# A change to a kernel

A Trainium2 kernel in raw Bass. Each change is traced through the code before it is run; then its result is given, and at the end why.

## The inputs

From the reference program:

~~~python
kernel_name = 'mk_seq_postln_d1_jaxref_r8_44db34'
~~~

The reference program's inputs, by name, type and shape:

~~~text
L0_attn_hidden_states: float32 [2, 1024, 512]
L0_attn_up_w: float32 [128, 512]
L0_attn_gate_w: float32 [128, 512]
L0_attn_local_point: float32 [128]
L0_attn_local_approx_output: float32 [512, 128]
L0_attn_fuse_weight: float32 [512, 128, 6]
L0_attn_discount_factor: float32 [6]
L0_attn_ffn_gate_w: float32 [1248, 512]
L0_attn_ffn_up_w: float32 [1248, 512]
L0_attn_ffn_down_w: float32 [512, 1248]
L0_ffn_c1_w: float32 [16, 512]
L0_ffn_c2_w: float32 [1792, 16]
L0_ffn_w1: float32 [1792, 512]
L0_ffn_w2t: float32 [1792, 512]
~~~

## The kernel

This version passes the check below. Parts that the changes do not touch are left out, as marked.

~~~python
from contextlib import ExitStack
import concourse.bass as bass
from concourse import mybir
F32 = mybir.dt.float32
F16 = mybir.dt.float16
BF16 = mybir.dt.bfloat16
I32 = mybir.dt.int32
U8 = mybir.dt.uint8
ALU = mybir.AluOpType
ACT = mybir.ActivationFunctionType
AX = mybir.AxisListType
P = 128
TOKENS, H, S, G = 2048, 512, 128, 6
F1, F2, RANK, SPARSITY = 1248, 1792, 16, 32
THD, EPS = 2.5, 1e-5
KC = H // P
GT = 512
GROUPS = TOKENS // GT
TPG = GT // P
# ... lines 20 to 23 left out
BLOCKS = F2 // SPARSITY
# ... lines 25 to 27 left out
PB = PICK_COLS // SPARSITY
BPC = P // SPARSITY
# ... lines 30 to 36 left out
TERMS = G + 1
RING = 3
XT_AT = W2_AT
FUSE_AT = XT_AT + 2 * KC * GT
UG_AT = FUSE_AT + (TERMS + 1) * H
TERM_AT = UG_AT + KC * 2 * S
THIRD_XT_AT = TERM_AT + TERMS * GT
assert THIRD_XT_AT + KC * GT <= W1_AT - W1_SLOT
TOP = 13
# ... lines 46 to 52 stand in the diff
SPREAD_TILES = GROUPS * TPG
HT = GT // 2
KH = KC // 2
# ... lines 56 to 68 left out
class Steps:
    def __init__(self, engine, sem):
        self.engine, self.sem, self.n = engine, sem, 0
    def did(self, instruction):
        instruction.then_inc(self.sem, 1)
# ... lines 74 to 80 stand in the diff
            return ctx.enter_context(nc.sbuf_tensor(name, shape, dt))
        def sem(name):
            return ctx.enter_context(nc.semaphore(name))
        big = sb("big", [P, 2 * BIG_WORDS], F16)
        big16, big32 = big[:, :], big[:, :].bitcast(F32)
        rows = sb("rows", [P, GROUPS * TPG, H], F32)
        xs = sb("xs", [P, GROUPS * 2 * KC * GT], F16)
        work = sb("work", [P, 2 * 3072], F16)
        work32 = work[:, :].bitcast(F32)
        c2_stack = sb("c2_stack", [P, F2], BF16)
# ... lines 91 to 98 stand in the diff
        parts = sb("parts", [P, 16], BF16)
        ident16 = sb("ident16", [P, P], BF16)
        first_sums = sb("first_sums", [P, 3 * 2 * 3 * BLK], F16)
        c2_later, c2_last = [const_sb[:, i:i + 1] for i in (2, 3)]
        c1_hi_part, c1_lo_part = [c1_parts[:, :].rearrange("p (k a r) -> p k a r", k=KC, a=2)[:, :, a, :] for a in range(2)]
# ... lines 104 to 109 stand in the diff
        w2_part_max = sc[:, 0:5]
        x_quarter = sc[:, 8:12]
        ug_exp, ug_scale, ug_inv, last_inv = [sc[:, i:i + 1] for i in (12, 13, 14, 4)]
# ... lines 113 to 117 left out
        factor = sc[:, 53:53 + G]
# ... lines 119 to 124 left out
        f_part, f_max, f_exp, f_scale, f_inv = small[:, 4:8], small[:, 27:28], small[:, 28:29], small[:, 29:30], small[:, 30:31]
        fuse_scale = small[:, 31:31 + TERMS]
        u_max, d_max, d_two, k_two, factor_max, silu_first = [small[:, i:i + 1] for i in range(38, 44)]
# ... lines 128 to 130 left out
        fuse_raw = [words(FUSE_AT + (m + 1) * H, H) for m in range(TERMS)]
        ug = words(UG_AT, KC * 2 * S)
        def fuse_part(m, part):
            at = 2 * (FUSE_AT + m * H) + part * H
            return big16[:, at:at + H]
        def term_part(m, part, a=0, n=GT):
            at = 2 * (TERM_AT + m * GT) + part * GT + a
            return big16[:, at:at + n]
        term = [work32[:, i * GT:(i + 1) * GT] for i in range(RING)]
        delta_size = work32[:, RING * GT:(RING + 1) * GT]
# ... lines 141 to 148 left out
        def x_part16(g, part, kc, a=0, n=GT):
            return xs[:, bass.ds(g * (2 * KC * GT) + ((part * KC + kc) * GT + a), n)]
        act32 = [work32[:, j * GT:(j + 1) * GT] for j in range(2)]
        def act_part(pair, j, part, a=0, n=GT):
# ... lines 153 to 198 left out
        def late_part(u, j, part, a=0, n=GT):
            at = 2 * AUX_AT + (u - LATE) * (4 * GT) + (2 * j + part) * GT + a
            return big16[:, at:at + n]
        spread_rows = nc.dram_tensor("spread_rows", [BLOCKS, SPREAD_TILES * P], F16).ap()
        def bank(name):
            return ctx.enter_context(nc.psum_tensor(name, [P, 512], F32))
        pa, pb, pick_a, pick_b = bank("pa"), bank("pb"), bank("pick_a"), bank("pick_b")
        acc = [bank(f"acc{t}") for t in range(TPG)]
        pick_bank = [pick_a, pick_b]
# ... lines 208 to 214 stand in the diff
        w1_in = [sem("w1_in0"), sem("w1_in1")]
        w2_in = [sem(f"w2_in{i}") for i in range(5)]
        out_done = sem("out_done")
# ... lines 218 to 221 left out
        term_used, delta_sized = sem("term_used"), sem("delta_sized")
# ... lines 223 to 230 left out
        factor_ready, fuse_hi, u_copied, xhi_ready = sem("factor_ready"), sem("fuse_hi"), sem("u_copied"), sem("xhi_ready")
        term_hi, c2_cast = sem("term_hi"), sem("c2_cast")
        ug_scaled, ug_hi, ug_lo, last_ready = sem("ug_scaled"), sem("ug_hi"), sem("ug_lo"), sem("last_ready")
        point_negated, warm_ready, ident_ready = sem("point_negated"), sem("warm_ready"), sem("ident_ready")
        sum_copied = sem("sum_copied")
        silu_ready, act_hi = sem("silu_ready"), sem("act_hi")
        w1_hi, w2_hi = sem("w1_hi"), sem("w2_hi")
        x1_hi, c1_hi = sem("x1_hi"), sem("c1_hi")
        gate_scaled = sem("gate_scaled")
        act_lo, peak_ready, term_lo = sem("act_lo"), sem("peak_ready"), sem("term_lo")
        first_lo = sem("first_lo")
        fuse_lo = sem("fuse_lo")
        vstep = sem("vstep")
        delta_ready, terms_ready, banks_added = sem("delta_ready"), sem("terms_ready"), sem("banks_added")
        term_scaled, fuse_scaled, c2_rest = sem("term_scaled"), sem("fuse_scaled"), sem("c2_rest")
        max_part, x_scaled, w_scaled, xlo_ready = sem("max_part"), sem("x_scaled"), sem("w_scaled"), sem("xlo_ready")
        w1_lo, w2_lo, swiglu_ready = sem("w1_lo"), sem("w2_lo"), sem("swiglu_ready")
# ... lines 248 to 250 left out
        f_scaled, t_scaled = sem("f_scaled"), sem("t_scaled")
# ... lines 252 to 263 left out
        FUSE_LOADS = ((0, 2), (2, 4), (4, 6), (6, TERMS))
        def u_bank(g):
            return (pa, pick_a)[g % 2]
        def delta_bank(g):
            return (pb, pick_b)[g % 2]
        block = ctx.enter_context(nc.Block())
        @block.sync
        def _(sp):
            def load_first(kc):
                sp.dma_start(xt[0][:, kc * GT:(kc + 1) * GT], x_t[:, kc, 0:GT]).then_inc(xt_in[0][kc], 16)
            def load_xt(g, pieces=range(KC)):
                for kc in pieces:
                    sp.dma_start(xt[g % 3][:, kc * GT:(kc + 1) * GT], x_t[:, kc, g * GT:(g + 1) * GT]).then_inc(xt_in[g][kc], 16)
# ... lines 277 to 292 stand in the diff
            half = C1 // 2 * W1_SLOT
            def load_w1(i):
                sp.dma_start(w1_raw[:, i * half:(i + 1) * half], w1_all[:, i * half:(i + 1) * half]).then_inc(w1_in[i], 16)
            load_w1(0)
            sp.wait_ge(xlo_ready, 1)
            load_xt(3)
            load_w1(1)
            sp.wait_ge(taylor_ready, GROUPS * TPG)
            for i, (c0, c1) in enumerate(W2_PIECES):
                if c0 == 8:
                    sp.wait_ge(xlo_ready, GROUPS)
                if c1 == C2:
                    sp.wait_ge(w1_lo, 3 * C1)
                sp.dma_start(w2_raw[:, c0 * W2_SLOT:c1 * W2_SLOT], w2_all[:, c0 * W2_SLOT:c1 * W2_SLOT]).then_inc(w2_in[i], 16)
            sp.sem_inc(x1t_ready, 1)
            def turn_winner(i):
                sp.wait_ge(winner_ready, i + 1)
                if i:
                    sp.wait_ge(spread_out, 16 * i)
                sp.dma_start(turned, winner[:, (i % 2) * P:(i % 2 + 1) * P], transpose=True).then_inc(winner_turned, 16)
                sp.wait_ge(winner_turned, 16 * (i + 1))
                sp.dma_start(spread_rows[:, i * P:(i + 1) * P], turned[0:BLOCKS, :]).then_inc(spread_out, 16)
            def turn_z(i):
                sp.wait_ge(z_cut, i + 1)
                sp.dma_start(z_stack, z_split, transpose=True).then_inc(z_turned, 16)
            def turn_x1(i):
                g, t = i // TPG, i % TPG
                sp.wait_ge(x1_lo, i + 1)
                for part in range(2):
                    at = (g * 2 + part) * KC * GT
                    dst = xs[:, at:at + KC * GT].rearrange("p (k t) -> p k t", k=KC)[:, :, t * P:(t + 1) * P]
                    sp.dma_start(dst, x1_part[part], transpose=True).then_inc(x1_turned, 16)
            def x1_arrived(i):
                sp.wait_ge(x1_turned, 32 * (i + 1))
                sp.sem_inc(x1t_ready, 1)
# ... lines 328 to 334 left out
            def load_spread(g, h, blocks=range(BPC)):
                at, (c0, c1) = 2 * SPREAD_AT[h], SPREAD_HALVES[h]
                sp.wait_ge(spread_out, 16 * TPG * (g + 1))
                dst = big16[:, at:at + (c1 - c0) * GT].rearrange("p (c t) -> p c t", c=c1 - c0)
                src = spread_rows[:, g * TPG * P:(g + 1) * TPG * P].rearrange("(c b) t -> b c t", b=BPC)
                for b in blocks:
                    sp.dma_start(dst[b * SPARSITY:(b + 1) * SPARSITY, :, :],
                                 src[b:b + 1, c0:c1, :].broadcast_to([SPARSITY, c1 - c0, GT])).then_inc(spread_in[g][h], 16)
            def store_rows(g):
                sp.wait_ge(rows_out, TPG * (g + 1))
# ... lines 345 to 351 left out
            sp.wait_ge(gate_ready, LAST * C1 + 7)
# ... lines 353 to 356 left out
            sp.wait_ge(gate_ready, LAST * C1 + 9)
# ... lines 358 to 361 left out
            def load_next(g, h):
                sp.wait_ge(pb_masked, (g - 1) * U2 + SPREAD_HALVES[h][1] // 2)
# ... lines 364 to 386 left out
            for t in range(TPG):
                tile = (GROUPS - 1) * TPG + t
                if t < TPG - 1:
                    sp.wait_ge(rows_out, tile + 1)
                else:
                    sp.wait_ge(last_row_out, 1)
                sp.dma_start(out[tile * P:(tile + 1) * P, :], rows[:, tile, :]).then_inc(out_done, 16)
            sp.wait_ge(out_done, 16 * (GROUPS - 1 + TPG))
        @block.tensor
        def _(pe):
# ... lines 397 to 422 left out
            def peaks(i, parts, dst):
                pe.wait_ge(max_part, PEAK_PARTS[i])
                if i == 0:
                    pe.wait_ge(ident_ready, 1)
# ... lines 427 to 429 left out
            def group_peaks(g, m):
                if g == 0 and m == 5:
                    return
                elif g == 0 and m is None:
                    pe.wait_ge(terms_ready, G)
# ... lines 435 to 437 left out
                elif g and m == (0, 3, 4, 4)[g]:
                    pe.wait_ge(terms_ready, min(g + 1, GROUPS - 1) * G)
# ... lines 440 to 445 left out
            def up_and_delta(g):
                pe.wait_ge(terms_ready, (g - 1) * G)
                products = ((u_bank(g), 0, u_ready), (delta_bank(g), S, delta_pre_ready))
                for i, (dst, col, done) in enumerate(products if g != 2 else products[::-1]):
# ... lines 450 to 454 left out
                    for kc in range(KC):
                        if i == 0:
                            pe.wait_ge(xt_in[g][kc], 16)
                        mm = nc.tensor.matmul(dst[:, :], ug_v[:, kc, col:col + S], xt[g % 3][:, kc * GT:(kc + 1) * GT],
                                              start=(kc == 0), stop=(kc == KC - 1))
                    mm.then_inc(done, 1)
            def last_products():
                g = GROUPS - 1
                pe.wait_ge(terms_ready, (g - 1) * G)
# ... lines 464 to 466 left out
                for dst, col, done in ((delta_bank(g), S, delta_pre_ready), (u_bank(g), 0, u_ready)):
                    for kc in range(KC):
                        for wp, xp in ((0, 0), (0, 1), (1, 0)):
                            at = kc * 2 * S + col
                            mm = nc.tensor.matmul(dst[:, :], ug_part(wp)[:, at:at + S], x_part16(g, xp, kc),
# ... lines 472 to 477 stand in the diff
                        pe.wait_ge(fuse_lo, m + 1)
# ... lines 479 to 485 stand in the diff
                            mm.then_inc(taylor_ready, 1)
                        if g == 0 and m == G and t == 1:
                            group_peaks(0, None)
                    if m < G:
                        mm.then_inc(term_used, 1)
                    group_peaks(g, m)
            def both_products(g, order):
                for part, kc in order:
                    dst, col, done = ((delta_bank(g), S, delta_pre_ready), (u_bank(g), 0, u_ready))[part]
                    if part == 0:
                        if g == 0:
                            pe.wait_ge(ug_in[kc], 16)
                        pe.wait_ge(xt_in[g][kc], 16)
                    mm = nc.tensor.matmul(dst[:, :], ug_v[:, kc, col:col + S], xt[g % 3][:, kc * GT:(kc + 1) * GT],
# ... lines 500 to 506 stand in the diff
            for _ in range(WARM):
                nc.tensor.matmul(acc[0][:, :], warm[:, 0:P], warm, start=True, stop=True)
            both_products(0, [(part, kc) for kc in range(KC) for part in range(2)])
            for g in range(GROUPS):
                if g == 0:
                    both_products(1, [(part, kc) for kc in range(KC) for part in range(2)])
# ... lines 513 to 517 left out
            def z_product(tile, g, t, dst):
                def part(at):
# ... lines 520 to 524 left out
                    for kc in range((at - KC // 2) * 2, (at - KC // 2) * 2 + 2):
                        for xp in range(2):
                            n = (2 - xp) * RANK
                            mm = nc.tensor.matmul(dst[:, 0:n], x_part16(g, xp, kc, t * P, P),
                                                  c1_parts[:, kc * 2 * RANK:kc * 2 * RANK + n],
                                                  start=(kc == 0 and xp == 0), stop=(kc == KC - 1 and xp == 1))
# ... lines 531 to 605 left out
            def second2(g, u, kind, after_first):
                before = g * U2 + u - 1
                for j in range(2):
                    c = (u - 1) * 2 + j if kind != "last" else C2 - 2 + j
                    if j == 0 and before in LOW_BY_DVE:
                        pe.wait_ge(first_lo, LOW_BY_DVE.index(before) + 1)
# ... lines 612 to 701 left out
            for t in range(2):
                second_tile(3, t, acc[t][:, :])
            unit2(3, 5, "none")
            second_tile(3, 2, acc[2][:, :])
# ... lines 706 to 708 left out
            for t in range(2):
                for u in (4, 5):
                    second_tile(u, t, acc[t][:, :])
            for t in range(2):
                second_tile(6, t, acc[t][:, :], done=True)
            for u in (4, 5, 6):
                second_tile(u, 2, acc[2][:, :], done=(u == U2 - 1))
            for h, bank in enumerate(last_halves):
                for u in (4, 5, 6):
                    second_tile(u, TPG - 1, bank, h * HALF, HALF, u == U2 - 1)
        @block.scalar
# ... lines 720 to 729 stand in the diff
                act.activation(fuse_part(m, 0), fuse_raw[m], ACT.Copy, scale=fuse_scale[:, m:m + 1]).then_inc(fuse_hi, 1)
            def x_hi(g, i):
                act.wait_ge(x_scaled, min(g + 1, GROUPS - 1))
                act.activation(xs[:, bass.ds(g * (2 * KC * GT), KC * GT)], xt[i], ACT.Copy,
                               scale=x_scale[:, bass.ds(g, 1)]).then_inc(xhi_ready, 1)
            def make_delta(g):
                act.wait_ge(delta_pre_ready, g + 1)
                if g == 0:
                    act.wait_ge(point_negated, 1)
                else:
                    act.wait_ge(terms_ready, g * G)
# ... lines 741 to 748 stand in the diff
                    act.wait_ge(taylor_ready, g * TPG + t + 1)
                    act.activation(rows[:, g * TPG + t, :], acc[t][:, :], ACT.Copy, scale=t_inv[:, g:g + 1]).then_inc(sum_copied, 1)
            def terms_high(g):
                act.wait_ge(u_ready, g + 1)
                act.wait_ge(term_scaled, g + 1)
                if g:
                    act.wait_ge(term_lo, g * TERMS + 1 - RING)
                act.activation(term[g * TERMS % RING], u_bank(g)[:, :], ACT.Copy, scale=t_in[:, g:g + 1]).then_inc(u_copied, 1)
                for m in range(TERMS):
                    n = g * TERMS + m
                    if m:
                        act.wait_ge(terms_ready, g * G + m)
                    else:
                        act.wait_ge(u_copied, g + 1)
                    if g and m < G:
                        act.wait_ge(term_used, (g - 1) * G + m + 1)
                    elif g:
                        act.wait_ge(taylor_ready, g * TPG)
                    act.activation(term_part(m, 0), term[n % RING], ACT.Copy).then_inc(term_hi, 1)
                    if g == 0 and m < G:
# ... lines 769 to 771 left out
                    if g == 1 and m == 1:
                        act.wait_ge(ug_scaled, 1)
                        act.activation(ug_part(0), ug, ACT.Copy, scale=ug_scale).then_inc(ug_hi, 1)
                    if g == 2 and m == 2:
                        x_hi(1, 1)
                    if g == 2 and m == 5:
                        act.wait_ge(c2_rest, 1)
                        act.activation(c2_round, c2_raw, ACT.Copy).then_inc(c2_cast, 1)
# ... lines 780 to 783 left out
            def w1_high(d0, d1):
                for d in range(d0, d1):
                    s = C1 - 1 - d
                    for k in range(3):
                        if d:
                            act.wait_ge(w1_lo, 3 * (d - 1) + k + 1)
# ... lines 790 to 797 stand in the diff
            make_delta(1)
            copy_sums(0)
            terms_high(1)
            make_delta(2)
            act.wait_ge(c1_scaled, 1)
            act.activation(c1_hi_part, c1_raw, ACT.Copy, scale=c1_scale).then_inc(c1_hi, 1)
            act.wait_ge(c2_in, 16)
            act.activation(c2_round, c2_raw, ACT.Copy).then_inc(c2_cast, 1)
# ... lines 806 to 812 left out
            act.activation(silu_first, disc_sb[:, 0:1], ACT.Silu)
            act.wait_ge(gate_scaled, 1)
            def swiglu(g, u, start=False, tile=None, slots=None):
                pair = g * U1 + u
                for j in range(2):
# ... lines 818 to 821 left out
                    act.activation(act32[j], pa[:, :], ACT.Silu, scale=gate_out[:, bass.ds(g, 1)]).then_inc(silu_ready, 1)
# ... lines 823 to 825 left out
                    act.activation(act_part(pair, j, 0), act32[j], ACT.Copy).then_inc(act_hi, 1)
# ... lines 827 to 830 left out
            def x1_high(tile):
                act.wait_ge(x1_ready, tile + 1)
                act.wait_ge(x1t_ready, tile + 1)
                act.activation(x1_part[0], rows[:, bass.ds(tile, 1), :].rearrange("p a m -> p (a m)"), ACT.Copy,
                               scale=X1_SCALE).then_inc(x1_hi, 1)
            def w2_high(c0, c1):
                act.wait_ge(w_scaled, 2)
                for c in range(c0, c1):
                    for k in range(2):
                        act.wait_ge(w2_lo, c * 2 + (k + 1))
                        act.activation(w2_part(c, k, 0)(0, H), big32[:, bass.ds(c * W2_SLOT + (W2_AT + W2_SHIFT + k * H), H)],
                                       ACT.Copy, scale=w_scale[:, 1:2]).then_inc(w2_hi, 1)
# ... lines 843 to 860 left out
            def sums_high(i):
                kind, at, *k = SUM_JOBS[i]
                act.wait_ge(quad_ready, i + 1)
                if kind == "w":
                    act.activation(w_sum_block(at, SLOT_S3, 0), quad[:, 0:BLK], ACT.Copy)
                    act.activation(w_trio(at, 0), quad[:, BLK:QUAD], ACT.Copy).then_inc(sums_hi, 1)
                else:
                    act.activation(x_sums(at, k[0], 0), quad[:, :], ACT.Copy).then_inc(sums_hi, 1)
# ... lines 869 to 879 left out
            def take_products(n):
# ... lines 881 to 883 left out
                act.activation(p1_and_57[:, 0:HT], pa[:, HT:GT], ACT.Copy).then_inc(p1_taken, 1)
# ... lines 885 to 887 left out
                act.activation(p57_kept, pb[:, :], ACT.Copy).then_inc(p57_taken, 1)
# ... lines 889 to 891 left out
                act.activation(q_kept, pa[:, HT:GT], ACT.Copy).then_inc(q_taken, 1)
            def hidden(g, u):
# ... lines 894 to 901 left out
                for j in range(2):
# ... lines 903 to 905 left out
                    act.activation(late_part(u, j, 0) if late else act_part(GROUPS * U1 + unit, j, 0), act32[j], ACT.Relu,
                                   scale=HID_SCALE)
                    act.activation(act32[j], act32[j], ACT.Relu, scale=HID_SCALE).then_inc(act_hi, 1)
# ... lines 909 to 911 left out
            def scale_row(t):
                tile = (GROUPS - 1) * TPG + t
                act.activation(rows[:, tile, :], rows[:, tile, :], ACT.Identity, bias=row_shift[:, t:t + 1],
                               scale=y[:, t:t + 1]).then_inc(rows_out, 1)
# ... lines 916 to 918 left out
            act.activation(c1_inv, const_sb[:, 4:5], ACT.Sqrt, scale=0.0)
# ... lines 920 to 927 left out
        def _(pool):
            def low(pair, j, n, halves=1):
                pool.wait_ge(act_hi, n + 1)
                nc.gpsimd.tensor_tensor(act_part(pair, j, 1), act32[j], act_part(pair, j, 0), ALU.subtract).then_inc(act_lo, halves)
            def terms_low(g):
                for m in range(0 if g else 1, TERMS):
                    n = g * TERMS + m
                    pool.wait_ge(term_hi, n + 1)
                    nc.gpsimd.tensor_tensor(term_part(m, 1), term[n % RING], term_part(m, 0), ALU.subtract).then_inc(term_lo, 1)
            def add_rows(g):
                pool.wait_ge(sum_copied, (g + 1) * TPG)
                pool.dma_start(rows[:, g * TPG:(g + 1) * TPG, :],
                               x[g * GT:(g + 1) * GT, :].rearrange("(t p) m -> p t m", p=P),
                               accum_op=ALU.add).then_inc(rows_in[g], 16)
# ... lines 942 to 951 left out
            def raise_quad(i):
# ... lines 953 to 979 left out
                if kind == "w":
# ... lines 981 to 986 left out
                    nc.gpsimd.tensor_tensor(blocks[2], blocks[2], blocks[1], ALU.subtract).then_inc(quad_ready, 1)
                else:
# ... lines 989 to 994 left out
                    nc.gpsimd.tensor_tensor(blocks[2], blocks[2], blocks[3], ALU.subtract).then_inc(quad_ready, 1)
            def lower_quad(i):
                kind, at, *k = SUM_JOBS[i]
                pool.wait_ge(sums_hi, i + 1)
                if kind == "w":
                    nc.gpsimd.tensor_tensor(w_sum_block(at, SLOT_S3, 1), quad[:, 0:BLK], w_sum_block(at, SLOT_S3, 0), ALU.subtract)
                    nc.gpsimd.tensor_tensor(w_trio(at, 1), quad[:, BLK:QUAD], w_trio(at, 0), ALU.subtract).then_inc(sums_lo, 1)
                else:
                    nc.gpsimd.tensor_tensor(x_sums(at, k[0], 1), quad[:, :], x_sums(at, k[0], 0), ALU.subtract).then_inc(sums_lo, 1)
            def add_products(n):
# ... lines 1005 to 1007 left out
                nc.gpsimd.tensor_tensor(p1_and_57[:, HT:GT], p57_kept[:, 0:HT], p57_kept[:, HT:GT], ALU.add).then_inc(p57_added, 1)
# ... lines 1009 to 1014 left out
            for n in range(GROUPS * U2):
# ... lines 1016 to 1021 left out
                for j in range(2):
                    m = N1 + n * 2 + j
                    if g == GROUPS - 1 and u >= LATE:
                        pool.wait_ge(act_hi, m + 1)
                        nc.gpsimd.tensor_tensor(late_part(u, j, 1), act32[j], late_part(u, j, 0), ALU.subtract).then_inc(act_lo, 1)
                    elif n not in LOW_BY_DVE:
                        low(GROUPS * U1 + n, j, m)
                    elif j:
                        pool.wait_ge(first_lo, LOW_BY_DVE.index(n) + 1)
                        low(GROUPS * U1 + n, j, m, 2)
        @block.vector
        def _(dve):
# ... lines 1034 to 1039 left out
            def power_scales(m, e, s, inv, signal, top=TOP):
                m, e, s, inv = (a.bitcast(I32) for a in (m, e, s, inv))
                step(v.tensor_scalar(e, m, 0x7F800000, None, ALU.bitwise_and))
                settle()
                step(v.tensor_scalar(e, e, float((127 - 40) << 23), float((127 + 40) << 23), ALU.max, ALU.min))
                settle()
                step(v.tensor_scalar(inv, e, float(-(top << 23)), None, ALU.add))
                v.tensor_scalar(s, e, -1.0, float((254 + top) << 23), ALU.mult, ALU.add).then_inc(signal, 1)
            def take_tile(tile, t, scalar):
                r = rows[:, bass.ds(tile, 1), :].rearrange("p a m -> p (a m)")
                v.scalar_tensor_tensor(out=r, in0=acc[t][:, :], scalar=scalar, in1=r,
                                       op0=ALU.mult, op1=ALU.add).then_inc(banks_added, 1)
# ... lines 1052 to 1055 left out
            def small_constants():
                dve.wait_ge(const_in, 16)
                step(v.tensor_copy(rev_wide[:, :].rearrange("p (b j) -> p b j", j=SPARSITY), rev32.unsqueeze(1).broadcast_to([P, PB, SPARSITY])))
            def rest_c2():
                dve.wait_ge(c2_cast, 1)
                v.scalar_tensor_tensor(out=c2_raw, in0=c2_round, scalar=c2_later, in1=c2_raw,
                                       op0=ALU.mult, op1=ALU.add).then_inc(c2_rest, 1)
            def stack_c2():
                dve.wait_ge(c2_cast, 2)
                v.scalar_tensor_tensor(out=c2_stack[:, :], in0=c2_round, scalar=c2_last, in1=c2_raw,
                                       op0=ALU.mult, op1=ALU.add).then_inc(c2_stacked, 1)
# ... lines 1067 to 1072 left out
            def w1_low(d0, d1):
                for d in range(d0, d1):
                    s = C1 - 1 - d
                    for k in range(3):
                        dve.wait_ge(w1_hi, 3 * d + k + 1)
                        v.scalar_tensor_tensor(out=w1_part(s, k, 1)(0, H), in0=w1_raw[:, s * W1_SLOT + k * H:s * W1_SLOT + (k + 1) * H],
                                               scalar=w_scale[:, 0:1], in1=w1_part(s, k, 0)(0, H),
                                               op0=ALU.mult, op1=ALU.subtract).then_inc(w1_lo, 1)
            def scale_phase1():
                peaks(PEAK_W1, 1, pb)
                power_scales(peak[:, 0:1], w_exp[:, 0:1], w_scale[:, 0:1], w_inv[:, 0:1], w_scaled)
# ... lines 1084 to 1097 left out
                dve.wait_ge(fuse_in[i], 16)
                step(v.tensor_reduce(f_part[:, i:i + 1], words(FUSE_AT + (m0 + 1) * H, (m1 - m0) * H), axis=AX.X, op=ALU.max,
                                     apply_absolute_value=True))
# ... lines 1101 to 1113 stand in the diff
                v.tensor_scalar(fuse_scale[:, 1:TERMS], factor, f_scale, None, ALU.mult).then_inc(fuse_scaled, 1)
            def x_piece(g, kc):
                dve.wait_ge(xt_in[g][kc], 16)
                step(v.tensor_reduce(x_quarter[:, kc:kc + 1], xt[g % 3][:, kc * GT:(kc + 1) * GT], axis=AX.X, op=ALU.max,
                                     apply_absolute_value=True))
            def x_whole(g):
                settle()
                v.tensor_reduce(x_part[:, g:g + 1], x_quarter, axis=AX.X, op=ALU.max).then_inc(max_part, 1)
            def x_max(g):
                for kc in range(KC):
                    dve.wait_ge(xt_in[g][kc], 16)
                v.tensor_reduce(x_part[:, g:g + 1], xt[g % 3], axis=AX.X, op=ALU.max,
                                apply_absolute_value=True).then_inc(max_part, 1)
            def size_u(g):
                dve.wait_ge(u_ready, g + 1)
                step(v.tensor_reduce(u_max, u_bank(g)[:, :], axis=AX.X, op=ALU.max, apply_absolute_value=True))
            def size_ug():
                v.tensor_reduce(ug_max, ug, axis=AX.X, op=ALU.max, apply_absolute_value=True).then_inc(max_part, 1)
            def scale_ug():
                power_scales(peak[:, 2:3], ug_exp, ug_scale, ug_inv, ug_scaled)
            def low_ug():
                dve.wait_ge(ug_hi, 1)
                v.scalar_tensor_tensor(out=ug_part(1), in0=ug, scalar=ug_scale, in1=ug_part(0),
                                       op0=ALU.mult, op1=ALU.subtract).then_inc(ug_lo, 1)
            def scale_last():
                power_scales(peak[:, 0:2], x_exp[:, 2:4], x_scale[:, 2:4], x_inv[:, 2:4], x_scaled)
# ... lines 1140 to 1143 left out
            def size_delta(g):
                dve.wait_ge(delta_sized, g + 1)
                step(v.tensor_reduce(d_max, delta_size, axis=AX.X, op=ALU.max))
            def bound_terms(g):
                settle()
                step(v.tensor_scalar(k_two, d_max, THD, 1.0, ALU.min, ALU.max))
                step(v.tensor_tensor(d_two, d_max, d_max, ALU.mult))
                settle()
                step(v.tensor_tensor(k_two, k_two, k_two, ALU.mult))
                step(v.tensor_tensor(d_two, d_two, d_two, ALU.mult))
                settle()
                step(v.scalar_tensor_tensor(out=d_two, in0=d_two, scalar=1.0, in1=k_two, op0=ALU.max, op1=ALU.mult))
            def bound_sums(g):
# ... lines 1157 to 1161 left out
                v.scalar_tensor_tensor(out=t_part[:, g:g + 1], in0=d_two, scalar=f_inv, in1=u_max, op0=ALU.mult,
                                       op1=ALU.mult).then_inc(max_part, 1)
            def keep_delta(g):
                dve.wait_ge(delta_sized, g + 1)
                step(v.scalar_tensor_tensor(out=u_bank(g)[:, :], in0=delta_size, scalar=THD, in1=delta_bank(g)[:, :],
                                            op0=ALU.is_le, op1=ALU.mult))
            def scale_terms(g):
                at, n, bank = ((0, 2, acc[TPG - 1]), (1, 1, delta_bank(0)), (3, 3, delta_bank(1)), (4, 1, delta_bank(2)))[g]
# ... lines 1170 to 1172 left out
                power_scales(peak[:, n - 1:n], t_exp[:, g:g + 1], t_scale[:, g:g + 1], t_inv[:, g:g + 1], t_scaled)
                dve.wait_ge(t_scaled, g + 1)
                if g == GROUPS - 1:
                    v.scalar_tensor_tensor(out=t_in[:, g:g + 1], in0=t_scale[:, g:g + 1], scalar=f_inv, in1=last_inv,
                                           op0=ALU.mult, op1=ALU.mult).then_inc(term_scaled, 1)
                    return
                v.tensor_tensor(t_in[:, g:g + 1], t_scale[:, g:g + 1], f_inv, ALU.mult).then_inc(term_scaled, 1)
            def first_term_low():
                dve.wait_ge(term_hi, 1)
                v.tensor_tensor(term_part(0, 1), term[0], term_part(0, 0), ALU.subtract).then_inc(term_lo, 1)
            def make_terms(g):
                for m in range(1, TERMS):
                    n = g * TERMS + m
                    if m == 1:
                        dve.wait_ge(u_copied, g + 1)
                        dve.wait_ge(delta_ready, g + 1)
                    else:
# ... lines 1190 to 1202 stand in the diff
                        between_terms(g, m)
            def fuse_low(m):
                dve.wait_ge(fuse_hi, m + 1)
                v.scalar_tensor_tensor(out=fuse_part(m, 1), in0=fuse_raw[m], scalar=fuse_scale[:, m:m + 1], in1=fuse_part(m, 0),
                                       op0=ALU.mult, op1=ALU.subtract).then_inc(fuse_lo, 1)
# ... lines 1208 to 1217 left out
            def x_low(g):
# ... lines 1219 to 1221 left out
                v.scalar_tensor_tensor(out=lo, in0=xt[g % 3], scalar=x_scale[:, g:g + 1], in1=hi,
                                       op0=ALU.mult, op1=ALU.subtract).then_inc(xlo_ready, 1)
            def scale_c1():
                power_scales(peak[:, 1:2], c1_exp, c1_scale, c1_inv, c1_scaled)
            def low_c1():
# ... lines 1227 to 1255 stand in the diff
            bound_terms(1)
            bound_sums(1)
            x_piece(1, 2)
            x_piece(1, 3)
            x_whole(1)
            dve.wait_ge(small_in, 16)
# ... lines 1262 to 1265 left out
            power_scales(peak[:, 0:1], x_exp[:, 1:2], x_scale[:, 1:2], x_inv[:, 1:2], x_scaled)
# ... lines 1267 to 1271 left out
            size_u(2)
            size_delta(2)
            bound_terms(2)
# ... lines 1275 to 1319 left out
            def normalise(g, signal, tiles=range(TPG), low=None, mask=None):
# ... lines 1321 to 1343 left out
                for t in tiles:
                    v.tensor_scalar(row(g, t), row(g, t), mv[:, t, 0:1], y[:, t:t + 1],
                                    ALU.subtract, ALU.mult).then_inc(signal, 1)
# ... lines 1347 to 1377 left out
            def x1_low(tile):
                dve.wait_ge(x1_hi, tile + 1)
                v.scalar_tensor_tensor(out=x1_part[1], in0=rows[:, bass.ds(tile, 1), :].rearrange("p a m -> p (a m)"),
                                       scalar=X1_SCALE, in1=x1_part[0], op0=ALU.mult, op1=ALU.subtract).then_inc(x1_lo, 1)
            def cut_z(tile, src):
# ... lines 1383 to 1395 left out
                v.tensor_tensor(pieces(6, 2), wide(z_rest, 2), pieces(3, 2), ALU.subtract).then_inc(z_cut, 1)
            def find_hits(tile, k, src):
# ... lines 1398 to 1404 left out
                v.tensor_tensor(h, s, block_max[b].unsqueeze(2).broadcast_to([P, PB, SPARSITY]), ALU.is_equal).then_inc(score_used, 1)
# ... lines 1406 to 1421 left out
            def w2_low(c0, c1):
                dve.wait_ge(w_scaled, 2)
                for c in range(c0, c1):
                    for k in range(2):
                        dve.wait_ge(w2_hi, c * 2 + (k + 1))
                        v.scalar_tensor_tensor(out=w2_part(c, k, 1)(0, H), in0=big32[:, bass.ds(c * W2_SLOT + (W2_AT + W2_SHIFT + k * H), H)],
                                               scalar=w_scale[:, 1:2], in1=w2_part(c, k, 0)(0, H),
                                               op0=ALU.mult, op1=ALU.subtract).then_inc(w2_lo, 1)
# ... lines 1430 to 1541 left out
            def low_first(n):
                pair = GROUPS * U1 + n
                dve.wait_ge(act_hi, N1 + 2 * n + 1)
                v.tensor_tensor(act_part(pair, 0, 1), act32[0], act_part(pair, 0, 0), ALU.subtract).then_inc(first_lo, 1)
# ... lines 1546 to 1572 left out
            def start_root(t):
                settle()
                v.tensor_scalar(ve[:, t:t + 1], mv[:, t, 1:2], EPS, None, ALU.add).then_inc(ve_ready, 1)
# ... lines 1576 to 1588 left out
            def take_half(h):
                r = rows[:, GROUPS * TPG - 1, h * HALF:(h + 1) * HALF]
                dve.wait_ge(sparse_ready, GROUPS * TPG + h)
                v.scalar_tensor_tensor(out=r, in0=last_halves[h], scalar=hid_out, in1=r,
                                       op0=ALU.mult, op1=ALU.add).then_inc(banks_added, 1)
# ... lines 1594 to 1613 left out
            start_root(3)
            invert_root(3)
# ... lines 1616 to 1623 stand in the diff
        piece = p // RANK
        for at, cut in ((0, piece // 3), (2, piece % 3)):
            c[p, at] = -1.0 if cut >= 1 else 0.0
# ... lines 1627 to 1633 stand in the diff
           L0_ffn_c1_w, L0_ffn_c2_w, L0_ffn_w1, L0_ffn_w2t):
    import numpy as np
    import concourse.bacc as bacc
    from concourse import mybir as _mybir
    from concourse.bass_utils import run_bass_kernel_spmd
    a = np.asarray
    X = a(L0_attn_hidden_states).reshape(TOKENS, H)
    def chunks_first(w):
        return w.reshape(-1, P, KC, P).transpose(3, 0, 2, 1)
    def padded(w, axis):
        pad = [(0, 0), (0, 0)]
        pad[axis] = (0, C1 * P - F1)
        return np.pad(w, pad)
    gate, up = (chunks_first(padded(a(w), 0)).reshape(P, C1, H) for w in (L0_attn_ffn_gate_w, L0_attn_ffn_up_w))
    down = padded(a(L0_attn_ffn_down_w), 1).T.reshape(C1, P, H).transpose(1, 0, 2)
    w1 = chunks_first(a(L0_ffn_w1)).reshape(P, C2, H)
    w2 = a(L0_ffn_w2t).reshape(C2, P, H).transpose(1, 0, 2)
    fuse = np.concatenate([a(L0_attn_local_approx_output)[:, :, None], a(L0_attn_fuse_weight)], axis=2)
    ug = np.concatenate([a(L0_attn_up_w), a(L0_attn_gate_w)], axis=0)
    arrays = {
# ... lines 1654 to 1667 stand in the diff
    args = [nc.dram_tensor(f"in_{k}", arrays[k].shape, F32, kind="ExternalInput").ap() for k in INPUTS]
    args.append(nc.dram_tensor("out_0", (TOKENS, H), F32, kind="ExternalOutput").ap())
    program(nc, *args)
    r = run_bass_kernel_spmd(nc, [{f"in_{k}": v for k, v in arrays.items()}], core_ids=[0])
    return r.results[0]["out_0"].reshape(a(L0_attn_hidden_states).shape)
~~~

## The check

Each version is built for the chip and then run in the instruction-level simulator with its race detector on. The run must end, and the outputs must be finite and agree with the reference within bounds. A version can fail by a data race, a semaphore race, a deadlock, NaN or inf, wrong values, a read of memory that it has not written, or a refusal by the build. The simulator fills memory that was never written with NaN and refuses most reads of bytes that still belong to an earlier tile.

## Change 1, to the kernel above

~~~diff
--- before.py
+++ after.py
@@ -46,7 +46,7 @@
 X1_SCALE = 2.0 ** 9
 TOP2 = 12
 HID_SCALE = 2.0 ** -17
-CONST_COLS = 5 + SPARSITY + P
+CONST_COLS = 5 + SPARSITY + P + 1 + G
 PEAK_PARTS = (2, 3, 6, 9, 10, 11, 12)
 PEAK_X1, PEAK_W1, PEAK_W2 = 2, GROUPS + 1, GROUPS + 2
 X_ORDER = (0, 3, 1, 2)
@@ -74,7 +74,7 @@
         self.n += 1
     def settle(self):
         self.engine.wait_ge(self.sem, self.n)
-def program(nc, x, x_t, ug_t, point, discount, fuse_t, w1_all, c1_t, c2_rep, w2_all, consts, out):
+def program(nc, x, x_t, ug_t, fuse_t, w1_all, c1_t, c2_rep, w2_all, consts, out):
     ctx = ExitStack()
     with ctx:
         def sb(name, shape, dt):
@@ -91,8 +91,6 @@
         c1_parts = sb("c1_parts", [P, KC * 2 * RANK], F16)
         const_sb = sb("const_sb", [P, CONST_COLS], F32)
         rev_wide = sb("rev_wide", [P, PICK_COLS], F16)
-        point_sb = sb("point_sb", [P, 1], F32)
-        disc_sb = sb("disc_sb", [P, G], F32)
         sc = sb("sc", [P, 64], F32)
         small = sb("small", [P, 44], F32)
         quad = sb("quad", [P, QUAD], F32)
@@ -104,6 +102,7 @@
         own_rank = const_sb[:, 4:5]
         rev32 = const_sb[:, 5:5 + SPARSITY]
         ident32 = const_sb[:, 5 + SPARSITY:5 + SPARSITY + P]
+        point_sb, disc_sb = const_sb[:, CONST_COLS - 1 - G:CONST_COLS - G], const_sb[:, CONST_COLS - G:]
         peak = sc[:, 5:8]
         x_part, t_part, w_part = parts[:, 0:4], parts[:, 4:8], parts[:, 8:12]
         c1_part, ug_max = parts[:, 12:13], parts[:, 13:14]
@@ -208,7 +207,7 @@
         HALF = H // 2
         last_halves = (acc[TPG - 1][:, 0:HALF], pick_b[:, 0:HALF])
         fuse_in = [sem(f"fuse_in{i}") for i in range(4)]
-        vectors_in, const_in, small_in, c2_in = [sem(n) for n in ("vectors_in", "const_in", "small_in", "c2_in")]
+        const_in, small_in, c2_in = [sem(n) for n in ("const_in", "small_in", "c2_in")]
         ug_in = [sem(f"ug_in{kc}") for kc in range(KC)]
         xt_in = [[sem(f"xt_in{g}_{kc}") for kc in range(KC)] for g in range(GROUPS)]
         rows_in = [sem(f"rows_in{g}") for g in range(GROUPS)]
@@ -277,16 +276,15 @@
             def load_fuse(i):
                 m0, m1 = FUSE_LOADS[i]
                 sp.dma_start(words(FUSE_AT + (m0 + 1) * H, (m1 - m0) * H), fuse_t[:, m0 * H:m1 * H]).then_inc(fuse_in[i], 16)
-            load_first(0)
-            load_first(1)
+            for kc in range(KC):
+                load_first(kc)
+            sp.dma_start(const_sb[:, :], consts).then_inc(const_in, 16)
             load_fuse(0)
-            load_first(2)
             load_fuse(1)
-            load_first(3)
+            load_xt(1, range(0, 1))
             load_fuse(2)
             load_fuse(3)
-            sp.dma_start(const_sb[:, :], consts).then_inc(const_in, 16)
-            load_xt(1)
+            load_xt(1, range(1, KC))
             load_xt(2)
             sp.dma_start(c1_raw, c1_t).then_inc(small_in, 16)
             sp.dma_start(c2_raw, c2_rep).then_inc(c2_in, 16)
@@ -472,6 +470,12 @@
                                                   start=(kc == 0 and wp == xp), stop=(kc == KC - 1 and wp == 1))
                     mm.then_inc(done, 1)
             def taylor(g):
+                if g == 0:
+                    pe.wait_ge(term_hi, 1)
+                    pe.wait_ge(fuse_lo, 1)
+                    for t in range(TPG):
+                        for fp in range(2):
+                            nc.tensor.matmul(acc[t][:, :], term_part(0, 0, t * P, P), fuse_part(0, fp), start=(fp == 0), stop=False)
                 for m in range(TERMS):
                     pe.wait_ge(term_lo, g * TERMS + m + 1)
                     if g == 0:
@@ -479,7 +483,7 @@
                     for t in range(TPG):
                         if m == 0 and g:
                             pe.wait_ge(sum_copied, (g - 1) * TPG + t + 1)
-                        for tp, fp in ((0, 0), (0, 1), (1, 0)):
+                        for tp, fp in ((0, 0), (0, 1), (1, 0)) if g or m else ((1, 0),):
                             mm = nc.tensor.matmul(acc[t][:, :], term_part(m, tp, t * P, P), fuse_part(m, fp),
                                                   start=(m == 0 and tp == fp), stop=(m == G and tp == 1))
                         if m == G:
@@ -500,7 +504,7 @@
                                           start=(kc == 0), stop=(kc == KC - 1))
                     if kc == KC - 1:
                         mm.then_inc(done, 1)
-                    if g == 1 and part == 1 and kc == 1:
+                    if g == 1 and part == 0 and kc == 2:
                         pe.wait_ge(delta_ready, 1)
                         peaks(0, [x_part[:, 0:1], t_part[:, 0:1]], acc[TPG - 1])
             pe.wait_ge(warm_ready, 1)
@@ -720,10 +724,9 @@
         def _(act):
             for kc in range(KC):
                 act.dma_start(ug[:, kc * 2 * S:(kc + 1) * 2 * S], ug_t[:, kc * 2 * S:(kc + 1) * 2 * S]).then_inc(ug_in[kc], 16)
-            for dst, src in ((point_sb[:, :], point), (disc_sb[:, :], discount)):
-                act.dma_start(dst, src).then_inc(vectors_in, 16)
-            act.wait_ge(vectors_in, 16 * 2)
-            act.activation(factor, disc_sb[:, :], ACT.Exp, scale=-1.0).then_inc(factor_ready, 1)
+            act.wait_ge(const_in, 16)
+            act.activation(factor, disc_sb, ACT.Exp, scale=-1.0).then_inc(factor_ready, 1)
+            act.activation(ident16[:, :], ident32, ACT.Copy).then_inc(ident_ready, 1)
             def fuse_high(m):
                 if m:
                     act.wait_ge(fuse_lo, m)
@@ -741,8 +744,8 @@
                 if g == GROUPS - 1:
                     act.wait_ge(last_ready, 1)
                 inv = last_inv if g == GROUPS - 1 else 1.0
-                act.activation(delta_size, delta_bank(g)[:, :], ACT.Abs, bias=point_sb[:, 0:1], scale=inv).then_inc(delta_sized, 1)
-                act.activation(delta_bank(g)[:, :], delta_bank(g)[:, :], ACT.Identity, bias=point_sb[:, 0:1],
+                act.activation(delta_size, delta_bank(g)[:, :], ACT.Abs, bias=point_sb, scale=inv).then_inc(delta_sized, 1)
+                act.activation(delta_bank(g)[:, :], delta_bank(g)[:, :], ACT.Identity, bias=point_sb,
                                scale=inv).then_inc(delta_ready, 1)
             def copy_sums(g, tiles=range(TPG)):
                 for t in tiles:
@@ -790,8 +793,6 @@
                         act.activation(w1_part(s, k, 0)(0, H), w1_raw[:, s * W1_SLOT + k * H:s * W1_SLOT + (k + 1) * H],
                                        ACT.Copy, scale=w_scale[:, 0:1]).then_inc(w1_hi, 1)
             make_delta(0)
-            act.wait_ge(const_in, 16)
-            act.activation(ident16[:, :], ident32, ACT.Copy).then_inc(ident_ready, 1)
             act.wait_ge(fuse_scaled, 1)
             fuse_high(0)
             terms_high(0)
@@ -1101,13 +1102,24 @@
             def size_factor():
                 dve.wait_ge(factor_ready, 1)
                 step(v.tensor_reduce(factor_max, factor, axis=AX.X, op=ALU.max))
-            def scale_fuse():
+            def scale_fuse_and_bound_first():
+                e, s, inv = (a.bitcast(I32) for a in (f_exp, f_scale, f_inv))
                 settle()
                 step(v.tensor_reduce(f_max, f_part, axis=AX.X, op=ALU.max))
+                step(v.tensor_scalar(k_two, d_max, THD, 1.0, ALU.min, ALU.max))
+                step(v.tensor_tensor(d_two, d_max, d_max, ALU.mult))
                 settle()
                 step(v.scalar_tensor_tensor(out=f_max, in0=factor_max, scalar=1.0, in1=f_max, op0=ALU.max, op1=ALU.mult))
-                settle()
-                power_scales(f_max, f_exp, f_scale, f_inv, f_scaled)
+                step(v.tensor_tensor(k_two, k_two, k_two, ALU.mult))
+                step(v.tensor_tensor(d_two, d_two, d_two, ALU.mult))
+                settle()
+                step(v.tensor_scalar(e, f_max.bitcast(I32), 0x7F800000, None, ALU.bitwise_and))
+                step(v.scalar_tensor_tensor(out=d_two, in0=d_two, scalar=1.0, in1=k_two, op0=ALU.max, op1=ALU.mult))
+                settle()
+                step(v.tensor_scalar(e, e, float((127 - 40) << 23), float((127 + 40) << 23), ALU.max, ALU.min))
+                settle()
+                step(v.tensor_scalar(inv, e, float(-(TOP << 23)), None, ALU.add))
+                v.tensor_scalar(s, e, -1.0, float((254 + TOP) << 23), ALU.mult, ALU.add).then_inc(f_scaled, 1)
             def spread_fuse_scale():
                 dve.wait_ge(f_scaled, 1)
                 step(v.tensor_copy(fuse_scale[:, 0:1], f_scale))
@@ -1190,13 +1202,13 @@
                         dve.wait_ge(terms_ready, g * G + m - 1)
                     if n >= RING:
                         dve.wait_ge(term_lo, n + 1 - RING)
-                    if n == 1:
-                        first_term_low()
                     if m == 5:
                         keep_delta(g)
                         settle()
                     v.tensor_tensor(term[n % RING], term[(n - 1) % RING], (u_bank if m >= 5 else delta_bank)(g)[:, :],
                                     ALU.mult).then_inc(terms_ready, 1)
+                    if n == 1:
+                        first_term_low()
                     if g == 0:
                         fuse_low(m)
                     else:
@@ -1227,29 +1239,26 @@
                 dve.wait_ge(c1_hi, 1)
                 v.scalar_tensor_tensor(out=c1_lo_part, in0=c1_raw, scalar=c1_scale, in1=c1_hi_part, op0=ALU.mult, op1=ALU.subtract).then_inc(c1_lo, 1)
             v.memset(warm, 0.0).then_inc(warm_ready, 1)
-            x_piece(0, 0)
-            x_piece(0, 1)
+            for kc in range(KC):
+                x_piece(0, kc)
+            x_whole(0)
+            dve.wait_ge(const_in, 16)
+            v.tensor_scalar(point_sb, point_sb, -1.0, None, ALU.mult).then_inc(point_negated, 1)
             fuse_max(0)
-            x_piece(0, 2)
+            size_factor()
             fuse_max(1)
-            dve.wait_ge(vectors_in, 16 * 2)
-            v.tensor_scalar(point_sb[:, 0:1], point_sb[:, 0:1], -1.0, None, ALU.mult).then_inc(point_negated, 1)
-            size_factor()
-            x_piece(0, 3)
-            x_whole(0)
+            size_delta(0)
+            size_u(0)
             fuse_max(2)
-            size_delta(0)
-            bound_terms(0)
-            size_u(0)
             fuse_max(3)
-            scale_fuse()
+            scale_fuse_and_bound_first()
             bound_sums(0)
             spread_fuse_scale()
-            x_piece(1, 0)
             scale_terms(0)
             power_scales(peak[:, 0:1], x_exp[:, 0:1], x_scale[:, 0:1], x_inv[:, 0:1], x_scaled)
             fuse_low(0)
             make_terms(0)
+            x_piece(1, 0)
             x_piece(1, 1)
             size_u(1)
             size_delta(1)
@@ -1616,8 +1625,8 @@
             refine_root(3)
             v.tensor_scalar(row(3, TPG - 1), row(3, TPG - 1), mv[:, TPG - 1, 0:1], y[:, TPG - 1:TPG],
                             ALU.subtract, ALU.mult).then_inc(last_row_out, 1)
-INPUTS = ["x", "x_t", "ug_t", "point", "discount", "fuse_t", "w1_all", "c1_t", "c2_rep", "w2_all", "consts"]
-def constants():
+INPUTS = ["x", "x_t", "ug_t", "fuse_t", "w1_all", "c1_t", "c2_rep", "w2_all", "consts"]
+def constants(point, discount):
     import numpy as np
     c = np.zeros((P, CONST_COLS), np.float32)
     for p in range(P):
@@ -1627,7 +1636,9 @@
             c[p, at + 1] = -1.0 if cut == 2 else 0.0
     c[:, 4] = SPARSITY - np.arange(P) % SPARSITY
     c[:, 5:5 + SPARSITY] = np.arange(SPARSITY, 0, -1)
-    c[:, 5 + SPARSITY:] = np.eye(P)
+    c[:, 5 + SPARSITY:5 + SPARSITY + P] = np.eye(P)
+    c[:, CONST_COLS - 1 - G] = point.reshape(S)
+    c[:, CONST_COLS - G:] = discount.reshape(1, G)
     return c
 def kernel(L0_attn_hidden_states, L0_attn_up_w, L0_attn_gate_w, L0_attn_local_point, L0_attn_local_approx_output,
            L0_attn_fuse_weight, L0_attn_discount_factor, L0_attn_ffn_gate_w, L0_attn_ffn_up_w, L0_attn_ffn_down_w,
@@ -1654,14 +1665,12 @@
         "x": X,
         "x_t": X.T.reshape(KC, P, TOKENS).transpose(1, 0, 2),
         "ug_t": ug.T.reshape(KC, P, 2 * S).transpose(1, 0, 2).reshape(P, -1),
-        "point": a(L0_attn_local_point).reshape(S, 1),
-        "discount": np.tile(a(L0_attn_discount_factor).reshape(1, G), (P, 1)),
         "fuse_t": fuse.transpose(1, 2, 0).reshape(S, -1),
         "w1_all": np.stack([gate, up, down], axis=2).reshape(P, -1),
         "c1_t": a(L0_ffn_c1_w).T.reshape(KC, P, RANK).transpose(1, 0, 2),
         "c2_rep": np.tile(a(L0_ffn_c2_w).T, (COPIES, 1)),
         "w2_all": np.stack([w1, w2], axis=2).reshape(P, -1),
-        "consts": constants(),
+        "consts": constants(a(L0_attn_local_point), a(L0_attn_discount_factor)),
     }
     arrays = {k: np.ascontiguousarray(v) for k, v in arrays.items()}
     nc = bacc.Bacc("TRN2", target_bir_lowering=False, num_devices=1, dynamic_dma_scratch_size=4096)
~~~

### Trace

1. The hunks, in order.
 - `CONST_COLS` grows by 1 + G = 7, from 165 to 172 columns. The `point` and `discount` arguments go.
 - `point_sb`, `disc_sb` become column views of `const_sb`. Semaphore `vectors_in` goes.
 - SP: four `load_first`, then consts, fuse 0, fuse 1, xt(1) piece 0, fuse 2, fuse 3, the rest of xt(1).
 - PE: `taylor(0)` begins with 8 early matmuls into acc[0..3], waiting on `term_hi` and `fuse_lo`; its m = 0 loop keeps only (1, 0).
 - PE: `peaks(0)` moves within `both_products(1)` from part 1, kc 1 to part 0, kc 2.
 - ACT: waits on `const_in`; makes `factor`, then `ident16`, early. Bias operands become views.
 - DVE: `scale_fuse` is merged with `bound_terms(0)`; `first_term_low` moves behind the product that increments `terms_ready`; the opening sequence is reordered.
 - Host: the constants carry point and discount.

2. Do the new columns hold the right bytes? The identity takes 37..164, `point_sb` is column 172 - 7 = 165, and `disc_sb` is 166..171. The host writes `c[:, CONST_COLS - 1 - G] = point.reshape(S)` with S = 128 = P, and a (1, 6) row broadcast into six columns. Exact fit. `const_sb` gains 28 bytes per partition and loses two tensors of the same payload, so space hardly moves.

3. Are those bytes read before they arrive? ACT has `act.wait_ge(const_in, 16)` before `factor` and `ident16`. DVE has `dve.wait_ge(const_in, 16)` before negating `point_sb` in place. The ACT reads touch columns 37..164 and 166..171, and the negation column 165, so they are disjoint. `make_delta(0)` waits `point_negated`. `silu_first` reads `disc_sb[:, 0:1]` much later. The removed `vectors_in` waits have their replacements.

4. Does the SP reorder stall anything? The listed loads up to `load_xt(2)` have no waits between them, each carries its own semaphore, and xt has three slots for groups 0 to 2. Nothing here can block.

5. Can `peaks(0)` at (part 0, kc 2) deadlock? It needs `delta_ready` 1, `ident_ready` 1 and `max_part` 2. The two `max_part` increments are `x_whole(0)` and `bound_sums(0)`. DVE reaches the second after `size_delta(0)`, `size_u(0)` and the four fuse loads, and of PE's work these need only the group 0 products, which PE finished earlier. `x_piece(1, 0)` now follows `make_terms(0)`, so DVE needs nothing from group 1 here. No cycle.

6. Is the merged scale function settled between dependent operations? The first `settle()` covers `f_part`, `factor_max`, `d_max`, `u_max`. Then `f_max`, `k_two`, `d_two` are written, settle; the squares and the `f_max` product, settle; `e` and the final `d_two`, settle; the clamp of `e`, settle; `inv` and `s`. This is `power_scales` and `bound_terms` interleaved, with every dependency covered. `bound_sums(0)` has a left-out head; its visible operands `d_two`, `f_inv`, `u_max` are all produced by stepped instructions, as before the change.

7. `x_quarter`: `x_piece(1, 0)` overwrites column 0 after `x_whole(0)` read it, on the same engine with the settles of `scale_fuse_and_bound_first` between, which wait for steps issued after that read. No loss.

8. The early matmuls. For each t, fp = 0 has `start=True` and fp = 1 accumulates; later (1, 0) has `start=(m == 0 and tp == fp)` = False. The products summed are the same three, and the group's first matmul still clears the bits, as the Trainium skill's PSUM page demands. acc[3] earlier held the peaks read by `scale_terms(0)`. That read leads to `term_scaled`, which ACT awaits before `u_copied` and then `term_hi` 1. So the PE write into acc[3] follows the DVE read. `fuse_lo` 1 covers both fuse parts 0.

9. `term_lo` now. It has two incrementers in group 0: DVE's `first_term_low` (m = 0) and Pool's `terms_low` from m = 1 (`range(0 if g else 1, TERMS)`). PE's first wait is `pe.wait_ge(term_lo, 1)`, meant for the DVE write of `term_part(0, 1)`. Which event orders the Pool increment behind the DVE one?

10. Before the change: at n = 1 DVE issued `first_term_low`, then the product with `.then_inc(terms_ready, 1)`. ACT at m = 1 waits `terms_ready` 1, converts, and increments `term_hi` to 2; Pool waits `term_hi` 2, then increments `term_lo`. The VectorE queue is strict FIFO and the product came behind, so the chain put Pool's increment after DVE's.

11. After the change: DVE issues the product first, so `terms_ready` becomes 1, and then `first_term_low`, which waits only `term_hi` 1. From `terms_ready` = 1 two branches run freely:
 - DVE: subtract into `term_part(0, 1)`, `term_lo` + 1.
 - ACT: `term_part(1, 0)`, `term_hi` = 2; Pool: `pool.wait_ge(term_hi, 2)`, subtract into `term_part(1, 1)`, `term_lo` + 1.
 Either increment can bring `term_lo` to 1.

12. Does another wait join the branches? ACT's `fuse_high(m)` waits `fuse_lo` m. `fuse_low(0)` runs before `make_terms(0)`, so `fuse_lo` = 1 says nothing of `first_term_low`; `fuse_lo` = 2 comes from `fuse_low(1)`, behind it. The three lines after `if g == 0 and m < G:` are left out; a wait for `fuse_lo` 2 ahead of the m = 1 conversion would close the gap. But `fuse_low(1)` itself needs `fuse_hi` 2, so the natural call there after m = 0 is for part 1, which by the printed rule waits only `fuse_lo` 1. The Pool lines have no wait but `term_hi`. No printed line joins them.

13. Consequences: PE's `term_lo` ≥ 1, and DVE's own `term_lo` wait of 1 at n = 3, can be met by Pool's increment. For PE that would leave the read of `term_part(0, 1)` unordered with its write. In ordinary timing the DVE subtract runs directly, while the other branch needs an ACT and a Pool instruction, so numbers would likely come out right; the ordering fault remains.

14. A correction on m = 1 and later: PE's wait of `term_lo` 2 needs both increments, so only the first value is ambiguous. Groups 1 to 3 use Pool alone and are unaffected.

15. Weighing: layout, loads, PSUM groups and settles close. The one open place is `term_lo`, where moving `first_term_low` behind the `terms_ready` increment removed the order between DVE's and Pool's increments. The forecast is a semaphore race on `term_lo`, ahead of any data race it would permit; the remaining doubt is the left-out ACT lines.

Verdict before the run: it fails with a semaphore race (chance of passing: 22 in 100).

### Result

The version failed with a semaphore race.

~~~text
SemaphoreRace: Pool (I-5889) increments semaphore 201:term_lo from 1 to 2 and is not ordered after PE (I-396)'s wait for it >= 1, which can be met by DVE (I-6538) (incremented it to 1) and also by this update: on hardware the wait may pass after either.
~~~

## Trying a fix

Steps 9 and 11 found this fault: in the message Pool's I-5889 is the term_low increment for m = 1, DVE's I-6538 is `first_term_low`, and PE's I-396 is the wait for `term_lo` 1. Pool must wait for `term_lo` 1 before its first increment.

~~~diff
--- before.py
+++ after.py
@@ -935,4 +935,6 @@
                     n = g * TERMS + m
                     pool.wait_ge(term_hi, n + 1)
+                    if n == 1:
+                        pool.wait_ge(term_lo, 1)
                     nc.gpsimd.tensor_tensor(term_part(m, 1), term[n % RING], term_part(m, 0), ALU.subtract).then_inc(term_lo, 1)
             def add_rows(g):
~~~

Only DVE can now bring `term_lo` to 1, and every Pool increment follows it, so the waits for 1 on PE and DVE have one meaning and no count changes. `first_term_low` needs `term_hi` 1 and an earlier DVE product, neither of which needs Pool, so no cycle arises. The new order of DVE's products stays. The remaining risk is a second fault in left-out lines or in the early matmuls, which seems small. Chance of passing: 87 in 100.

The patched version passed the check.

The run confirms that one Pool wait cures the fault; the patched version was not run on a chip. What it gives up is the overlap of Pool's m = 1 subtract with `first_term_low`. Two wordings fail: "term_low" is `terms_low`, and "Pool must wait for `term_lo` 1" is too strong, since a semaphore of its own for `first_term_low`, awaited by PE, could also serve.

## Why change 1 failed

An increment that a `wait_ge` does not count is safe when it is ordered after the wait, or after the increments that the wait counted. Before the change Pool's first increment had the second kind of order: `first_term_low()` stood ahead of the n = 1 product on VectorE's strict FIFO queue.

A chip could be harmed: the engines run unsynchronized, so a Pool increment landing first would let PE read `term_part(0, 1)` before its write. Usual timing makes that unlikely (not run).

The trace in hindsight. The forecast was right, and steps 9 to 11 decided it. One claim is false, the second half of step 13's first sentence: it counts DVE's wait of 1 at n = 3 as open to Pool's increment. DVE first waits for `terms_ready` 2 there, whose product stands behind `first_term_low` on DVE, so DVE's own increment has already met the wait. The message does not name it.

Step 14's count holds: Pool's m = 2 increment needs `terms_ready` 2 as well, so `term_lo` 2 does need DVE's increment.

Step 12 rested on left-out ACT lines; the failing result settles that they hold no ordering wait. Step 6 leaned on the unseen head of `bound_sums`; the patched version passed with it unchanged, so the check found no fault there.

To carry over. When an instruction is moved behind one that releases other engines, check whether it increments a semaphore that those engines, or engines that they release in turn (here Pool, through ACT), also increment: its old place may have been the only order between the increments.
